# A change to a kernel

A Trainium2 kernel in raw Bass. Each change is traced through the code before it is run; then its result is given, and at the end why.

## The kernel

This version passes the check below. Parts that the changes do not touch are left out, as marked.

~~~python
from contextlib import ExitStack, contextmanager
import numpy as np
import concourse.bass as bass
from concourse import mybir
ALU = mybir.AluOpType
ACT = mybir.ActivationFunctionType
F32 = mybir.dt.float32
BF16 = mybir.dt.bfloat16
I32 = mybir.dt.int32
I16 = mybir.dt.int16
AX_X = mybir.AxisListType.X
P = 128
F = 128
TG = 4
GE = TG * P
R = 8
NBASIS = 4
UNROLL = 4
PEEL = 8
# ... lines 20 to 26 stand in the diff
UNIT_LAG = 10
CB = 3
CHUNK_STEPS = 8
class Step:
    def __init__(self, i, c, unroll=UNROLL):
        self.i, self.c, self.unroll = i, c, unroll
    def behind(self, n):
        return Step(self.i, self.c - n, self.unroll)
    def at(self, lag):
        return self.i * self.unroll + (self.c - lag)
    def use(self, slots, lag):
        return self.i * (self.unroll // slots) + (self.c - lag) // slots
    def slot(self, slots, lag):
        return (self.c - lag) % slots
    def live(self, lag, n, start=0):
        return not isinstance(self.i, int) or start <= self.c - lag < n
def run_steps(eng, n, tail, body, unroll=UNROLL, peel=PEEL):
    for c in range(peel):
        body(Step(0, c, unroll))
    with eng.Fori(0, (n - peel) // unroll) as i:
        for k in range(unroll):
            body(Step(i, peel + k, unroll))
    for c in range(n, n + tail):
        body(Step(0, c, unroll))
def run_span(eng, start, end, tail, body, peel=PEEL, unroll=UNROLL):
    for c in range(start, start + peel):
        body(Step(0, c, unroll))
    turns = (end - start - peel) // unroll
    if turns:
        with eng.Fori(0, turns) as i:
            for k in range(unroll):
                body(Step(i, start + peel + k, unroll))
    for c in range(end, end + tail):
        body(Step(0, c, unroll))
def need(eng, sem, value):
    if not isinstance(value, int) or value > 0:
        eng.wait_ge(sem, value)
def apart(eng, s_gate):
    eng.sem_inc(s_gate, 1)
class Chain:
    def __init__(self, eng, sem):
        self.eng, self.sem, self.n = eng, sem, 0
    def __call__(self, instruction):
        instruction.then_inc(self.sem, 1)
        self.n += 1
        self.eng.wait_ge(self.sem, self.n)
class Graph:
    def __init__(self, nc, ctx, N, E):
        self.N, self.E = N, E
        self.NBLK = -(-N // P)
        self.NBX = self.NBLK + 1
        self.NG = -(-(-(-E // GE)) // (2 * UNROLL)) * (2 * UNROLL)
        self.NT = self.NG * TG
        self.QP = self.NG // 4
        self.EQ = 4 * GE
        self.ELAST = E - (self.NG - 1) * GE
        self.NROWS = self.NBLK * P
        self.TRASH = self.NROWS
        assert 0 < self.ELAST <= GE and self.ELAST % TG == 0 and self.QP <= P
        assert self.NG >= max(64, self.NBLK) and self.NBLK % 2 == 0 and self.NBX % 3 == 0
        assert self.NROWS + P < PAD_DST
        fits = UNITS * (self.NG - UNIT_LAG) - self.NBX
        self.NA = fits // (UNITS + 2) // UNROLL * UNROLL
        self.NTA = self.NA * TG
        self.NMAIN = self.NA * GE // UNIT
        self.CLEAR = -(-(self.NBLK + 2) // (self.NA // TG)) * P
        self.NCLEAR = -(-(self.NROWS + 2 * P) // self.CLEAR)
        self.NACC = self.NCLEAR * self.CLEAR
        self.NCH = self.NBX // CB
        self.NEARLY = max(self.NCH // 3, self.NCH - TG * self.NCLEAR // CHUNK_STEPS)
        self.NLATE = self.NCH - self.NEARLY
        self.NLS = self.NLATE * CHUNK_STEPS
        assert 2 * CHUNK_STEPS <= self.NLS <= TG * self.NCLEAR
        self.NSET = self.NG - self.NA - UNIT_LAG
        self.NU = UNITS * self.NSET
        self.NFIX = self.NU - self.NMAIN
        assert self.NBX <= self.NFIX <= P and self.NMAIN <= 512 and self.NA >= 16
        self.acc_dram = [nc.dram_tensor(f"acc_dram{j}", [self.NACC, F], F32).ap() for j in range(TG)]
        self.split_dram = nc.dram_tensor("split_dram", [self.NBX * P, 3 * F], BF16).ap()
        self.rows_dram = nc.dram_tensor("rows_dram", [self.NG, 3, GE], BF16).ap()
        self.msg_dram = nc.dram_tensor("msg_dram", [self.NA * GE, F + 1], F32).ap()
        self.span_dram = nc.dram_tensor("span_dram", [2, self.NG], F32).ap()
        self.table_dram = [nc.dram_tensor(f"table_dram{k}", [self.NROWS * R, F], F32).ap() for k in range(2)]
# ... lines 110 to 116 stand in the diff
        self.rstd = sb("rstd", [P, NBX])
        self.shift = sb("shift", [P, NBX])
        self.cnt = sb("cnt", [P, NBX, R])
        self.src16 = sb("rcnt3", [P, max(NBX * 3 * R, self.EQ)], BF16)
        self.rcnt3 = self.src16[:, 0:NBX * 3 * R].rearrange("p (b r) -> p b r", r=3 * R)
        self.dstcol = sb("dstcol", [P, NT])
        self.local16 = sb("local16", [P, NT], BF16)
        self.srccol = sb("srccol", [P, NT])
        self.etcol = sb("etcol", [P, NT])
        self.base = sb("base", [P, NG], I32)
        self.base_f = sb("base_f", [P, NG])
        self.blk = sb("blk", [P, NG], I32)
        self.mask_hi = sb("mask_hi", [P, NG])
        self.mask_lo = sb("mask_lo", [P, NG])
        self.neg_nid = sb("neg_nid", [P, NG])
        self.nid_res = sb("nid_res", [P, NG])
        self.want = sb("want", [P, NG])
        self.ctl = sb("ctl", [P, 2], I32)
        self.ident = sb("ident", [P, P])
        self.part = sb("part", [P, 1])
        self.iota_r = sb("iota_r", [P, R])
        self.iota_c = sb("iota_c", [P, P, TG], BF16)
        self.eps = sb("eps", [P, 1])
        self.coef = sb("coef", [2, P], BF16)
        self.zero16 = sb("zero16", [1, 512], BF16)
        self.ones3 = sb("ones3", [P, P], BF16)
        self.bias3 = sb("bias3", [P, 512], BF16)
        self.pow2 = sb("pow2", [P, 1])
        self.dup_above = sb("dup_above", [P, 1])
        self.trash_row = sb("trash_row", [P, 1])
        self.w1 = sb("w1", [F, F])
        self.w2 = sb("w2", [F, F])
        self.b1c = sb("b1c", [F, 1])
        self.neg_b1 = sb("neg_b1", [F, 1])
        self.wrel = [sb(f"wrel{k}", [F, R * F]) for k in range(2)]
        self.wroot = [sb(f"wroot{k}", [F, F]) for k in range(2)]
        self.biasb = [sb(f"biasb{k}", [P, F]) for k in range(2)]
class Sorting:
    def __init__(self, nc, ctx, g):
        def sb(name, shape, dt=F32):
            return ctx.enter_context(nc.sbuf_tensor(name, shape, dt))
        self.unit_row = sb("unit_row", [P, g.NU], I32)
        self.unit_blk = sb("unit_blk", [P, g.NU], I32)
        self.unit_off = sb("unit_off", [P, g.NU])
        self.src_blk = sb("src_blk", [P, g.NTA], BF16)
        self.within = sb("within", [P, g.NTA], BF16)
        self.earlier = sb("earlier", [P, P], BF16)
# ... lines 164 to 166 left out
        self.s_cleared = nc.alloc_semaphore("s_cleared")
# ... lines 168 to 225 left out
def prepare(nc, g, so, x, src, dst, edge_type, W1, b1, W2, b2, basis, comp, root, bias):
    N, E, NG, NBLK, NBX, QP, EQ = g.N, g.E, g.NG, g.NBLK, g.NBX, g.QP, g.EQ
# ... lines 228 to 230 left out
    NR = 3
# ... lines 232 to 235 left out
    bounds = [0, PART * CB, 2 * PART * CB, NBX]
# ... lines 237 to 242 left out
    with ExitStack() as ctx:
        def sb(name, shape, dt=F32):
            return ctx.enter_context(nc.sbuf_tensor(name, shape, dt))
        def sem(name):
            return nc.alloc_semaphore(name)
# ... lines 248 to 250 left out
        spare = sb("spare", [P, max(EQ, g.NT)], I32)
        idt = spare[0:QP, 0:EQ]
# ... lines 253 to 266 left out
        iota_i = sb("iota_i", [P, R], I32)
        pow2_i = sb("pow2_i", [P, 1], I32)
        dst_i = spare[:, 0:g.NT]
# ... lines 270 to 273 left out
        one_lo = [spare[:, :].bitcast(BF16)[:, k * SLAB * LOW:(k + 1) * SLAB * LOW] for k in range(2)]
# ... lines 275 to 281 left out
        before = sb("before", [P, P])
# ... lines 283 to 287 left out
        room = spare[:, SLAB * LOW:]
# ... lines 289 to 299 left out
        comp_sb = [sb(f"comp_sb{k}", [P, R * NBASIS]) for k in range(2)]
        bn = sb("bn", [P, NBX, 6])
        bn_tmp = sb("bn_tmp", [P, NBX])
        h = [sb(f"h{k}", [P, CB, F]) for k in range(NH)]
        rest = [sb(f"rest{k}", [P, CB, F]) for k in range(NR)]
# ... lines 305 to 338 left out
        def _(sp):
# ... lines 340 to 352 left out
            def store_rows():
                sp.wait_ge(s_parts, 2)
                for half in range(3):
                    for s in range(4):
                        sp.dma_start(g.rows_dram[:, half, :].rearrange("(q s) e -> q s e", s=4)[:, s, :],
                                     (parts[:, half, :] if half < 2 else g.src16[0:QP, :])[:, s * GE:(s + 1) * GE]).then_inc(s_rows, 16)
# ... lines 359 to 372 left out
        def _(pool):
# ... lines 374 to 378 left out
            nc.gpsimd.iota(iota_i[:, :], [[1, R]], base=0, channel_multiplier=0).then_inc(s_iota, 1)
            nc.gpsimd.iota(first_i[:, :], [[P, NG]], base=0, channel_multiplier=0).then_inc(s_iota, 1)
            nc.gpsimd.iota(done_i[:, :], [[1, NG // 4], [0, 4]], base=1 - SETTLE // 4, channel_multiplier=0).then_inc(s_iota, 1)
# ... lines 382 to 387 left out
            for k in range(2):
                for r in range(R):
                    w = g.wrel[k][:, r * F:(r + 1) * F]
# ... lines 391 to 396 left out
        def _(act):
# ... lines 398 to 403 left out
            act.dma_start(g.w2[:, :], W2).then_inc(s_weights, 16)
            act.dma_start(b2b[:, :], b2.partition_broadcast(P)).then_inc(s_weights, 16)
            act.dma_start(g.w1[:, :], W1).then_inc(s_weights, 16)
            act.dma_start(g.b1c[:, :], b1.rearrange("(f a) -> f a", a=1)).then_inc(s_weights, 16)
            for k in range(2):
                act.dma_start(comp_sb[k][:, :], comp[k].rearrange("r b -> (r b)").partition_broadcast(P)).then_inc(s_weights, 16)
                act.dma_start(basis_sb[k][:, :, :], basis[k].rearrange("b i o -> i b o")).then_inc(s_weights, 16)
                act.dma_start(g.wroot[k][:, :], root[k]).then_inc(s_weights, 16)
# ... lines 412 to 422 left out
            def second_part(c):
                act.wait_ge(s_rest1, c + 1)
                nc.scalar.activation(split[c % NSP][:, :, 1, :], rest[c % NR][:, :, :], ACT.Copy).then_inc(s_part2, 1)
# ... lines 426 to 450 left out
        def _(pe):
            pe.wait_ge(s_iota, 9)
            def turn_ids(k):
                pe.wait_ge(s_idf, k + 1)
                for s in range(4):
                    need(pe, s_col, k * 4 + s - 3)
                    for j in range(TG):
                        ins = nc.tensor.transpose(g.bank[s][:, j * QP:(j + 1) * QP],
                                                  idf[k][:, s * GE + j:(s + 1) * GE:TG], g.ident[0:QP, 0:QP])
# ... lines 460 to 464 left out
            nc.tensor.matmul(g.bank[4][:, 0:F], neglog[:, :], g.w2[:, :], start=True, stop=True).then_inc(s_bsum, 1)
# ... lines 466 to 483 left out
        def _(dve):
            chain = Chain(dve, s_chain)
            v = nc.vector
            v.memset(g.xs[:, NBLK - 1:NBX, :], 0.0).then_inc(s_pads, 1)
            v.memset(ids[0][WIDE:QP, :], PAD_DST).then_inc(s_pads, 1)
            v.memset(ids[1][WIDE:QP, :], g.TRASH).then_inc(s_pads, 1)
            v.memset(ids[2][WIDE:QP, :], R).then_inc(s_pads, 1)
# ... lines 491 to 525 left out
            def third_part(c):
                dve.wait_ge(s_part2, c + 1)
                v.tensor_tensor(split[c % NSP][:, :, 2, :], rest[c % NR][:, :, :], split[c % NSP][:, :, 1, :],
                                ALU.subtract).then_inc(s_part3, 1)
            def split_chunks(c0, c1):
                for c in range(c0, c1):
                    need(dve, s_part3, c - NR + 1)
                    dve.wait_ge(s_part1, c + 1)
                    v.tensor_tensor(rest[c % NR][:, :, :], h[c % NH][:, :, :], split[c % NSP][:, :, 0, :],
# ... lines 535 to 571 left out
            def source_blocks():
                dve.wait_ge(s_col, 8)
                hi, top = spare[:, 0:NTA], spare[:, NTA:2 * NTA]
# ... lines 575 to 611 left out
            def fix_units():
# ... lines 613 to 618 left out
                chain(v.tensor_scalar(to_row, row, g.NA * GE - UNIT, None, ALU.min))
# ... lines 620 to 625 left out
                chain(v.tensor_scalar(to_blk, bin_i[:, 0:NFIX], NBX - 1, None, ALU.min))
# ... lines 627 to 630 left out
            def duplicates():
# ... lines 632 to 637 left out
                chain(v.memset(g.bias3[:, :], 0.0))
# ... lines 639 to 673 left out
            def biases():
                dve.wait_ge(s_bsum, 1)
                chain(v.tensor_tensor(bsum[:, :], g.bank[4][:, 0:F], b2b[:, :], ALU.add))
                for k in range(3):
                    chain(v.tensor_copy(bpart[k][:, :], bsum[:, :]))
                    chain(v.tensor_tensor(bsum[:, :], bsum[:, :], bpart[k][:, :], ALU.subtract))
                    for j in range(TG):
                        chain(v.tensor_copy(g.bias3[32 * k:32 * k + 1, j * F:(j + 1) * F], bpart[k][32 * k:32 * k + 1, :]))
# ... lines 682 to 731 left out
def filter_layer(nc, g, so, edge_attr, src):
    N, E, NG, NA, NBX = g.N, g.E, g.NG, g.NA, g.NBX
    NE = 4
    NTO = 4
    NU = 4
    HALF = TG // 2
    with ExitStack() as ctx:
        def sb(name, shape, dt=F32):
            return ctx.enter_context(nc.sbuf_tensor(name, shape, dt))
        def sem(name):
            return nc.alloc_semaphore(name)
        edges = [sb(f"edges{k}", [P, TG, F]) for k in range(NE)]
        rows = [sb(f"rows{k}", [2, GE], BF16) for k in range(NE)]
        low = [sb(f"low{k}", [P, 2, GE], BF16) for k in range(NE)]
# ... lines 746 to 753 left out
        edges_t = [sb(f"edges_t{k}", [F, GE]) for k in range(2)]
        log1p = [sb(f"log1p{k}", [F, GE]) for k in range(2)]
        soft = [sb(f"soft{k}", [F, GE]) for k in range(2)]
        factor = [sb(f"factor{k}", [P, GE]) for k in range(2)]
        same = [sb(f"same{k}", [P, TG, P]) for k in range(2)]
        flat = [same[k][:, :, :].rearrange("p j q -> p (j q)") for k in range(2)]
        one_hot = [flat[1].bitcast(BF16)[:, k * NBX * TG:(k + 1) * NBX * TG].rearrange("p (c j) -> p c j", j=TG) for k in range(2)]
        chosen = flat[0][:, 0:NBX * TG].rearrange("p (c j) -> p c j", j=TG)
# ... lines 762 to 765 left out
        types = [sb(f"types{k}", [P, TG, R], BF16) for k in range(2)]
        local = sb("local", [P, TG], BF16)
        dup = sb("dup", [P, TG])
        idx = [sb(f"idx{k}", [P, TG], I32) for k in range(NTO)]
# ... lines 770 to 772 left out
        counts = bank_s[:, 0:R]
        reduced = [bank_r[:, m * P:(m + 1) * P] for m in range(UNITS)]
        ranks = g.bank[6][:, 0:NBX]
# ... lines 776 to 813 left out
        def _(sp):
            def load_edges(s, k):
                need(sp, s_tr, s.at(NE - 1))
                if isinstance(s.i, int) and s.c == NG - 1 and g.ELAST < GE:
                    sp.dma_start(edges[k][0:g.ELAST // TG, :, :],
                                 edge_attr[(NG - 1) * GE:E, :].rearrange("(p j) f -> p j f", j=TG)).then_inc(s_edges[k], 16)
                else:
                    sp.dma_start(edges[k][:, :, :],
                                 edge_attr[bass.ds(s.at(0) * GE, GE), :].rearrange("(p j) f -> p j f", j=TG)).then_inc(s_edges[k], 16)
            def load_low(s, k):
                need(sp, s_hot, s.at(NE - 1))
                sp.dma_start(low[k][:, 0, :], g.rows_dram[bass.ds(s.at(0), 1), 1, :].rearrange("a e -> (a e)").partition_broadcast(P)).then_inc(s_rows[k], 16)
            def load_low_and_src(s, b, k):
# ... lines 827 to 830 left out
                sp.dma_start(low[k][:, :, :].rearrange("p h e -> p (h e)"),
# ... lines 832 to 845 left out
            def plain():
                def step(s):
                    if s.live(0, NA):
                        load_edges(s, s.slot(NE, 0))
                        load_low(s, s.slot(NE, 0))
                    if s.live(2, NA):
                        load_window(s)
                def clearing_step(s):
                    step(s)
                    clear(s.use(TG, 0), s.slot(TG, 0))
                def chunk_step(s):
                    m = s.use(CHUNK_STEPS, 0)
# ... lines 858 to 867 left out
            def adding(windows, start, peel):
                def step(s):
                    b = s.behind(start)
                    if s.live(0, NG, start):
# ... lines 872 to 875 left out
                        else:
# ... lines 877 to 880 left out
                            sp.dma_start(rows[k][:, :], g.rows_dram[bass.ds(s.at(0), 1), 0:2, :].rearrange("a h e -> (a h) e")).then_inc(s_rows[k], 16)
                            sp.dma_start(low[k][:, 1, :],
# ... lines 883 to 892 left out
                    if windows.own and s.live(UNIT_LAG, NA + g.NSET, NA):
# ... lines 894 to 898 left out
                        for m in range(UNITS):
                            row = sp.value_load(so.unit_row[0:1, bass.ds(b.at(UNIT_LAG) * UNITS + m, 1)], min_val=0, max_val=NA * GE - UNIT)
# ... lines 901 to 917 left out
        def _(pe):
            def turn_edges(s):
                need(pe, s_edges[s.slot(NE, 0)], s.use(NE, 0) * 16 + 16)
# ... lines 921 to 924 left out
            def first_layer(s, two_banks):
                need(pe, s_trc, s.at(1) + 1)
                need(pe, s_soft, s.at(2) if two_banks else s.at(1))
                nc.tensor.matmul(bank_z[s.slot(2, 1) if two_banks else 0][:, :], g.w1[:, :], edges_t[s.slot(2, 1)][:, :],
                                 start=True, stop=True).then_inc(s_z, 1)
            def second_layer(s):
# ... lines 931 to 933 left out
                nc.tensor.matmul(bank_e[:, :], g.ones3[0:96, :], g.bias3[0:96, :], start=True, stop=True)
                for j in range(TG):
                    ins = nc.tensor.matmul(bank_e[:, j * F:(j + 1) * F], soft[k][:, j * P:(j + 1) * P], g.w2[:, :],
                                           start=False, stop=True, skip_group_check=True)
                ins.then_inc(s_e, 1)
            def spread(s, windows, two_banks):
# ... lines 940 to 944 left out
                with windows.passes(pe) as w:
                    q = windows.number(s.at(2), w)
                    pe.wait_ge(s_hot, q + 1)
                    pe.wait_ge(s_win[s.slot(NE, 2)], windows.number(s.use(NE, 2), w) * 16 + 16)
# ... lines 949 to 958 left out
                    for j in range(TG):
                        ins = nc.tensor.matmul(counts, to_node[k][:, :, j], types[k][:, j, :], start=j == 0, stop=j == TG - 1)
# ... lines 961 to 982 left out
            def adding(windows, start, peel):
                def step(s):
                    b = s.behind(start)
# ... lines 986 to 989 left out
                    if s.live(2, NG, start) and not windows.own:
                        need(pe, s_rows[s.slot(NE, 2)], s.use(NE, 2) * 32 + 32)
                        need(pe, s_hot, windows.number(s.at(2)))
                        nc.tensor.matmul(bank_r[:, :], g.coef[0:2, :], rows[s.slot(NE, 2)][0:2, :],
# ... lines 994 to 1006 left out
                    if windows.own and s.live(UNIT_LAG + 2, NA + g.NSET, NA):
                        lag = UNIT_LAG + 2
                        need(pe, s_unit[b.slot(NU, lag)], b.use(NU, lag) * (16 * UNITS) + 16 * UNITS)
# ... lines 1010 to 1022 left out
        def _(act):
# ... lines 1024 to 1059 left out
            def plain():
                def step(s):
# ... lines 1062 to 1067 left out
                    if s.live(2, NA):
                        need(act, s_sc[s.slot(NTO, 2)], s.use(NTO, 2) * (16 * TG))
# ... lines 1070 to 1072 left out
                def chunk_step(s):
                    step(s)
                    if s.slot(CHUNK_STEPS, 0) == 0:
                        chunk_first(s.use(CHUNK_STEPS, 0))
                    if s.slot(CHUNK_STEPS, 0) == 2:
                        chunk_second(s.use(CHUNK_STEPS, 0))
                run_span(act, 0, g.NLS, 0, chunk_step, CHUNK_STEPS, CHUNK_STEPS)
                run_span(act, g.NLS, NA, 4, step, 0)
            def adding(windows, start, peel):
                def step(s):
                    b = s.behind(start)
# ... lines 1084 to 1115 left out
        def _(dve):
# ... lines 1117 to 1119 left out
            def edge_hot(s):
                k = s.slot(2, 2)
                need(dve, s_rows[s.slot(NE, 2)], s.use(NE, 2) * 16 + 16)
                need(dve, s_pass, s.at(3))
                v.tensor_scalar(to_edge[k][:, :, :].rearrange("p a b -> p (a b)"), low[s.slot(NE, 2)][:, 0, :],
                                g.want[:, bass.ds(s.at(2), 1)], None, ALU.is_equal).then_inc(s_hot, 1)
            def type_hot(s):
                k = s.slot(2, 2)
                four = bass.ds(s.at(2) * TG, TG)
                v.tensor_tensor(types[k][:, :, :], g.etcol[:, four].unsqueeze(2).to_broadcast([P, TG, R]),
                                g.iota_r[:, :].unsqueeze(1).to_broadcast([P, TG, R]), ALU.is_equal)
# ... lines 1131 to 1153 left out
            def plain():
                def step(s):
# ... lines 1156 to 1164 left out
                    if s.live(2, NA):
                        need(dve, s_rank, s.at(2) + 1)
                        v.tensor_tensor(chosen[:, :, :], one_hot[s.slot(2, 2)][:, :, :],
                                        ranks.unsqueeze(2).to_broadcast([P, NBX, TG]), ALU.mult).then_inc(s_sel, 1)
                    if s.live(1, NA):
                        v.tensor_tensor(one_hot[s.slot(2, 1)][:, :, :], g.iota_c[:, 0:NBX, :],
                                        so.src_blk[:, bass.ds(s.at(1) * TG, TG)].unsqueeze(1).to_broadcast([P, NBX, TG]),
# ... lines 1172 to 1177 left out
                    if s.live(2, NA):
# ... lines 1179 to 1182 left out
                        v.tensor_tensor(idx[s.slot(NTO, 2)][:, :], place[:, :], so.within[:, bass.ds(s.at(2) * TG, TG)],
                                        ALU.add).then_inc(s_idx, 1)
                def chunk_step(s):
                    step(s)
                    if s.slot(CHUNK_STEPS, 0) == 1:
                        chunk_remainder(s.use(CHUNK_STEPS, 0))
                    if s.slot(CHUNK_STEPS, 0) == 3:
                        chunk_third(s.use(CHUNK_STEPS, 0))
                run_span(dve, 0, g.NLS, 0, chunk_step, CHUNK_STEPS, CHUNK_STEPS)
                run_span(dve, g.NLS, NA, 4, step, 0)
            def add_unit(b, m):
# ... lines 1194 to 1196 left out
                at = dve.value_load(so.unit_blk[0:1, bass.ds(b.at(lag) * UNITS + m, 1)], min_val=0, max_val=NBX - 1)
# ... lines 1198 to 1200 left out
            def adding(windows, start, peel):
                def step(s):
                    b = s.behind(start)
# ... lines 1204 to 1223 left out
                    if s.live(1, NG, start):
                        k = s.slot(2, 1)
                        loads = 16 if windows.own else 32
                        need(dve, s_rows[s.slot(NE, 1)], s.use(NE, 1) * loads + loads)
                        need(dve, s_total, b.at(2))
                        v.tensor_tensor(same[k][:, :, :], low[s.slot(NE, 1)][:, 1, :].bitcast(I16).rearrange("q (p j) -> q j p", j=TG),
                                        g.srccol[:, bass.ds(s.at(1) * TG, TG)].unsqueeze(2).to_broadcast([P, TG, P]),
                                        ALU.is_equal).then_inc(s_same, 1)
                    if s.live(4, NG, start):
# ... lines 1233 to 1238 left out
                        v.tensor_tensor(idx[k][:, :], dup[:, :], g.srccol[:, bass.ds(s.at(4) * TG, TG)],
                                        ALU.max).then_inc(s_idx, 1)
                    if windows.own and s.live(UNIT_LAG + 1, NA + g.NSET, NA):
                        lag = UNIT_LAG + 1
                        need(dve, s_unit[b.slot(NU, lag)], b.use(NU, lag) * (16 * UNITS) + 16 * UNITS)
# ... lines 1244 to 1291 left out
        def _(pool):
            def plain():
                def step(s):
# ... lines 1295 to 1298 left out
                    for j in range(TG):
                        apart(pool, g.gate)
                        pool.indirect_dma_start(g.msg_dram[:, :], bass.IndirectOffsetOnAxis(ap=idx[k][:, j:j + 1], axis=0),
                                                total[k][:, j, :], None).then_inc(s_sc[k], 16)
                run_span(pool, 0, NA, 0, step)
            def adding(start):
                pool.wait_ge(so.s_cleared, 16 * TG * g.NCLEAR)
                def step(s):
                    k = s.slot(NTO, 0)
                    need(pool, s_idx, s.at(0) + 1)
                    for j in range(TG):
                        need(pool, s_sc[j], s.at(0) * 16)
                        apart(pool, g.gate)
                        pool.indirect_dma_start(g.acc_dram[j][:, :], bass.IndirectOffsetOnAxis(ap=idx[k][:, j:j + 1], axis=0),
# ... lines 1313 to 1320 left out
def make_table(nc, g, hacc):
    NBLK = g.NBLK
    HL = 2
    ML = HL + 2
    with ExitStack() as ctx:
        def sb(name, shape, dt=F32):
            return ctx.enter_context(nc.sbuf_tensor(f"{name}_0", shape, dt))
        def sem(name):
            return nc.alloc_semaphore(f"{name}_0")
        NST = 4
        h = [sb(f"th{k}", [P, F]) for k in range(2)]
        h_t = [sb(f"th_t{k}", [F, P]) for k in range(2)]
        made = [sb(f"made{k}", [P, R * F]) for k in range(NST)]
# ... lines 1334 to 1357 left out
        table = g.table_dram[0].rearrange("(b p r) f -> b p (r f)", p=P, r=R)
        wrel, wroot, biasb = g.wrel[0], g.wroot[0], g.biasb[0]
        block = ctx.enter_context(nc.Block())
        HALF = R * F // 2
# ... lines 1362 to 1369 left out
        def _(act):
            def step(s):
# ... lines 1372 to 1381 left out
                if s.live(ML, NBLK):
                    need(act, s_mm, s.at(ML) + 1)
                    need(act, s_out[s.slot(NST, ML)], s.use(NST, ML) * 16)
                    nc.scalar.activation(made[s.slot(NST, ML)][:, 0:HALF], g.bank[2 + s.slot(2, ML)][:, :], ACT.Copy)
                    nc.scalar.activation(made[s.slot(NST, ML)][:, HALF:], g.bank[4 + s.slot(2, ML)][:, :], ACT.Copy).then_inc(s_right, 1)
                if s.live(HL, NBLK):
# ... lines 1388 to 1390 left out
                    nc.scalar.activation(h_t[k][:, :], g.bank[k][:, 0:P], ACT.Copy).then_inc(s_trc, 1)
            blocks(act, step)
        @block.tensor
        def _(pe):
            def step(s):
                if s.live(ML, NBLK):
# ... lines 1397 to 1400 left out
                    nc.tensor.matmul(g.bank[2 + k][:, :], h_t[k][:, :], wrel[:, 0:HALF], start=True, stop=True)
                    nc.tensor.matmul(g.bank[4 + k][:, :], h_t[k][:, :], wrel[:, HALF:], start=True, stop=True)
                    nc.tensor.matmul(g.bank[6 + k][:, 0:F], h_t[k][:, :], wroot[:, :], start=True, stop=True).then_inc(s_mm, 1)
# ... lines 1404 to 1410 left out
        def _(dve):
# ... lines 1412 to 1414 left out
            chain(v.tensor_scalar(seg[:, :], g.srccol[:, :], float(R), None, ALU.mult))
            chain(v.tensor_tensor(seg[:, :], seg[:, :], g.etcol[:, :], ALU.add))
            chain(v.tensor_scalar(g.srccol[:, :], seg[:, :], float(g.NROWS * R - 1), None, ALU.min))
            def step(s):
                k0, k1, km = s.slot(2, 0), s.slot(2, 1), s.slot(2, ML)
                if s.live(0, NBLK):
                    for loaded in (s_sums, s_sums2):
                        need(dve, loaded[s.slot(4, 0)], s.use(4, 0) * (8 * TG) + 8 * TG)
                    v.tensor_reduce(added[k0][:, :], sums[s.slot(4, 0)][:, :, :].rearrange("p j f -> p f j"), AX_X, ALU.add).then_inc(s_added, 1)
                if s.live(ML, NBLK):
                    need(dve, s_mm, s.at(ML) + 1)
                    v.tensor_tensor(one(hacc, s.at(ML)), g.bank[6 + km][:, 0:F], biasb[:, :], ALU.add).then_inc(s_own, 1)
                if s.live(0, NBLK):
                    need(dve, s_added, s.at(0) + 1)
                    v.tensor_tensor(one(g.xs, s.at(0)), one(g.xs, s.at(0)), added[k0][:, :], ALU.add).then_inc(s_x, 1)
                if s.live(1, NBLK):
                    need(dve, s_std, s.at(1) + 1)
                    v.reciprocal(rstd[k1][:, :], rstd[k1][:, :]).then_inc(s_rstd, 1)
                if s.live(0, NBLK):
                    need(dve, s_x, s.at(0) + 1)
                    apart(dve, g.gate)
                    v.bn_stats(bn[k0][:, :], one(g.xs, s.at(0))).then_inc(s_bn, 1)
                if s.live(1, NBLK):
                    need(dve, s_h, s.at(2))
                    need(dve, s_rstd, s.at(1) + 1)
                    v.scalar_tensor_tensor(shift[k1][:, :], norm[k1][:, 0:1], -1.0, rstd[k1][:, :], ALU.mult, ALU.mult).then_inc(s_shift, 1)
                if s.live(0, NBLK):
                    need(dve, s_shift, s.at(1))
                    need(dve, s_bn, s.at(0) + 1)
                    apart(dve, g.gate)
                    v.bn_aggr(norm[k0][:, :], bn[k0][:, :]).then_inc(s_var, 1)
            blocks(dve, step)
        @block.gpsimd
        def _(pool):
            def step(s):
                if s.live(0, NBLK):
                    need(pool, s_added, s.at(3))
                    for j in range(TG // 2, TG):
                        pool.dma_start(sums[s.slot(4, 0)][:, j, :], g.acc_dram[j][bass.ds(s.at(0) * P, P), :]).then_inc(s_sums2[s.slot(4, 0)], 16)
            blocks(pool, step)
        @block.sync
        def _(sp):
            SL = ML + 3
            def step(s):
                if s.live(0, NBLK):
                    need(sp, s_added, s.at(3))
                    for j in range(TG // 2):
                        sp.dma_start(sums[s.slot(4, 0)][:, j, :], g.acc_dram[j][bass.ds(s.at(0) * P, P), :]).then_inc(s_sums[s.slot(4, 0)], 16)
                if s.live(SL, NBLK):
                    k = s.slot(NST, SL)
                    need(sp, s_right, s.at(SL) + 1)
                    sp.dma_start(table[bass.ds(s.at(SL), 1)].rearrange("a p c -> (a p) c"), made[k][:, :]).then_inc(s_out[k], 16)
            blocks(sp, step, SL)
            for k in range(NST):
                sp.wait_ge(s_out[k], 16 * len(range(k, NBLK, NST)))
def convolve(nc, g, hacc, which, out):
# ... lines 1471 to 1480 stand in the diff
    with ExitStack() as ctx:
        def sb(name, shape, dt=F32):
            return ctx.enter_context(nc.sbuf_tensor(f"{name}_{which}", shape, dt))
        def sem(name):
            return nc.alloc_semaphore(f"{name}_{which}")
        idx = [sb(f"cidx{k}", [P, TG], I32) for k in range(NGA)]
        got = [sb(f"got{k}", [P, TG, F]) for k in range(NGA)]
        local = sb("clocal", [P, TG], BF16)
# ... lines 1489 to 1512 stand in the diff
        s_pass = sem("c_pass")
        s_sum = sem("c_sum")
        if weigh:
            s_rows = [sem(f"c_rows{k}") for k in range(4)]
            s_dst = sem("c_dst")
            s_low = sem("c_low")
            s_hot = sem("c_hot")
            s_rate = sem("c_rate")
            s_by_type = sem("c_by_type")
            s_weight = sem("c_weight")
            s_counts = sem("c_counts")
            s_h = sem("u_h")
            s_tr = sem("u_tr")
            s_trc = sem("u_trc")
            s_mm = sem("u_mm")
            s_left = sem("u_left")
            s_right = sem("u_right")
            s_own = sem("u_own")
            s_nodes = sem("u_nodes")
            s_made = [sem(f"u_made{k}") for k in range(2)]
            table2 = g.table_dram[1].rearrange("(b p r) f -> b p (r f)", p=P, r=R)
            wrel, wroot, biasb = g.wrel[1], g.wroot[1], g.biasb[1]
            bank_t, bank_left, bank_right, bank_own = g.bank[4], g.bank[5], g.bank[6], g.bank[7]
        else:
            s_out = sem("u_out")
        block = ctx.enter_context(nc.Block())
        def one(ap, at):
            return ap[:, bass.ds(at, 1), :].rearrange("p a f -> p (a f)")
        def settled_sums(t):
            return 2 * min(4 * t + SETTLE, NG) if isinstance(t, int) else t * 8 + 2 * SETTLE
        def block_step(now, lag):
            return weigh and now.slot(4, lag) == 0 and now.live(lag, 4 * NBLK)
        if weigh:
            @block.sync
            def _(sp):
                def load_rows(s):
                    k = s.slot(4, 0)
                    need(sp, s_dst, s.at(3))
                    sp.dma_start(rows[k][:, :], g.rows_dram[bass.ds(s.at(0), 1), 0:2, :].rearrange("a h e -> (a h) e")).then_inc(s_rows[k], 16)
                def load_low(s):
                    k = s.slot(4, 0)
                    need(sp, s_hot, s.at(3))
                    sp.dma_start(low[k][:, :], g.rows_dram[bass.ds(s.at(0), 1), 1, :].rearrange("a e -> (a e)").partition_broadcast(P)).then_inc(s_rows[k], 16)
                def store_table(t, k, used):
                    need(sp, s_left, t + 1)
                    need(sp, s_right, t + 1)
                    sp.dma_start(table2[bass.ds(t, 1)].rearrange("a p c -> (a p) c"), made[k][:, :]).then_inc(s_made[k], 16)
                def settled():
                    def step(now):
                        if now.live(0, NG):
                            load_low(now)
                        if block_step(now, OUT0):
                            store_table(now.use(4, OUT0), now.slot(8, OUT0) // 4, None)
                    run_steps(sp, NG, TAIL, step, LONG, LATE)
                def finish():
                    own = sp.value_load(g.ctl[0:1, 0:1], min_val=0, max_val=1)
                    with sp.If(own):
                        run_steps(sp, NG, 0, load_low, LONG, HEAD)
                    with sp.Else():
                        run_steps(sp, NG, 0, load_rows, LONG, HEAD)
                    for_blocks(sp, NBLK, store_table)
                for_order(sp, g, settled, None, finish)
                for k in range(2):
                    sp.wait_ge(s_made[k], 16 * (NBLK // 2))
        else:
            @block.sync
            def _(sp):
                rest = g.N - (NBLK - 1) * P
                def settled():
                    def store(t):
                        need(sp, s_sum, settled_sums(t))
                        sp.dma_start(out[bass.ds(t * P, P), :], one(g.xs, t)).then_inc(s_out, 16)
                    whole = min(NBLK - 1, (NG - SETTLE) // 4)
                    with sp.Fori(0, whole) as t:
                        store(t)
                    for t in range(whole, NBLK - 1):
                        store(t)
                def finish():
                    sp.wait_ge(s_sum, 2 * NG)
                    own = sp.value_load(g.ctl[0:1, 0:1], min_val=0, max_val=1)
                    with sp.If(own):
                        sp.wait_ge(s_sum, 2 * NG)
                    with sp.Else():
                        sp.wait_ge(s_sum, 2 * NG * NBLK + 1)
                    with sp.Fori(0, NBLK - 1) as t:
                        sp.dma_start(out[bass.ds(t * P, P), :], one(g.xs, t)).then_inc(s_out, 16)
                for_order(sp, g, settled, None, finish)
                need(sp, s_sum, 2 * NG)
                sp.dma_start(out[(NBLK - 1) * P:g.N, :], g.xs[0:rest, NBLK - 1, :]).then_inc(s_out, 16)
                sp.wait_ge(s_out, 16 * NBLK)
        @block.gpsimd
        def _(pool):
            def step(s):
                k = s.slot(NGA, 0)
                need(pool, s_idx, s.at(0) + 1)
# ... lines 1608 to 1614 stand in the diff
            def turn(t):
                need(pe, s_h, t + 1)
                need(pe, s_trc, t)
                nc.tensor.transpose(bank_t[:, 0:P], h[:, :], g.ident[:, :]).then_inc(s_tr, 1)
            def multiply(t):
                need(pe, s_trc, t + 1)
                need(pe, s_left, t)
                need(pe, s_right, t)
                need(pe, s_own, t)
                nc.tensor.matmul(bank_left[:, :], h_t[:, :], wrel[:, 0:HALF], start=True, stop=True)
                nc.tensor.matmul(bank_right[:, :], h_t[:, :], wrel[:, HALF:], start=True, stop=True)
                nc.tensor.matmul(bank_own[:, 0:F], h_t[:, :], wroot[:, :], start=True, stop=True).then_inc(s_mm, 1)
            def program(windows, settled=False):
                def step(now):
                    s = now.behind(AHEAD)
                    if weigh and s.live(1, NG):
                        k = s.slot(2, 1)
                        need(pe, s_by_type, s.at(1) * 2)
                        if not windows.own:
                            nc.tensor.matmul(rates, g.zero16[0:1, 0:P], g.zero16[0:1, 0:TG * 3 * R], start=True, stop=True)
                        with windows.passes(pe) as w:
                            pe.wait_ge(s_hot, windows.number(s.at(1), w) + 1)
                            for j in range(TG):
                                ins = nc.tensor.matmul(rates[:, j * 3 * R:(j + 1) * 3 * R], to_edge[k][:, :, j], win[k][:, :],
                                                       start=windows.own, stop=True, skip_group_check=not windows.own)
                            ins.then_inc(s_rate, 1)
                    if weigh and s.live(0, NG) and not windows.own:
                        need(pe, s_rows[s.slot(4, 0)], s.use(4, 0) * 16 + 16)
                        need(pe, s_hot, windows.number(s.at(0)))
# ... lines 1644 to 1650 stand in the diff
                        with windows.passes(pe) as w:
                            pe.wait_ge(s_share, windows.number(s.at(3), w) + 1)
                            for j in range(TG):
                                ins = nc.tensor.matmul(window[k], share[k][:, j, :], got[ka][:, j, :], start=j == 0, stop=j == TG - 1)
                            ins.then_inc(s_pass, 1)
                    if settled and block_step(now, TR0):
                        turn(now.use(4, TR0))
                    if settled and block_step(now, MM0):
                        multiply(now.use(4, MM0))
                run_steps(pe, NG, TAIL if settled else AHEAD + 3, step, LONG, LATE if settled else HEAD)
            def finish():
                def body(t, k, used):
                    turn(t)
                    multiply(t)
                for_blocks(pe, NBLK, body)
            if weigh:
                for_order(pe, g, lambda: program(Windows(g, True), True), program, finish)
            else:
                for_windows(pe, g, program)
        @block.scalar
        def _(act):
            def rectify(t):
                need(act, s_tr, t)
                nc.scalar.activation(h[:, :], one(hacc, t), ACT.Relu).then_inc(s_h, 1)
            def copy_turned(t):
                need(act, s_tr, t + 1)
                need(act, s_mm, t)
                nc.scalar.activation(h_t[:, :], bank_t[:, 0:P], ACT.Copy).then_inc(s_trc, 1)
            def copy_right(t, k, used):
                need(act, s_mm, t + 1)
                need(act, s_made[k], used * 16)
                nc.scalar.activation(made[k][:, HALF:], bank_right[:, :], ACT.Copy).then_inc(s_right, 1)
            def program(windows, settled=False):
                share_lag = 2 if windows.own else 3
                def step(now):
                    s = now.behind(AHEAD)
                    if now.live(0, NG):
                        need(act, s_pass, windows.number(now.at(NGA - 1)))
                        nc.scalar.activation(idx[now.slot(NGA, 0)][:, :], g.srccol[:, bass.ds(now.at(0) * TG, TG)], ACT.Copy).then_inc(s_idx, 1)
                    if s.live(share_lag, NG):
                        k = s.slot(2, share_lag)
                        if weigh:
                            need(act, s_weight, s.at(share_lag) + 1)
                        if windows.own:
                            need(act, s_pass, s.at(share_lag + 1))
                        with windows.passes(act) as w:
                            act.wait_ge(s_node, windows.number(s.at(share_lag), w) + 1)
# ... lines 1698 to 1701 left out
                    if settled and block_step(now, H0):
                        need(act, s_sum, settled_sums(now.use(4, H0)))
                        rectify(now.use(4, H0))
                    if settled and block_step(now, TRC0):
                        copy_turned(now.use(4, TRC0))
                    if settled and block_step(now, MADE0):
                        copy_right(now.use(4, MADE0), now.slot(8, MADE0) // 4, now.use(8, MADE0))
                run_steps(act, NG, TAIL if settled else AHEAD + 3, step, LONG, LATE if settled else HEAD)
# ... lines 1710 to 1725 left out
        def _(dve):
            v = nc.vector
            def rate_window(windows, s, w):
# ... lines 1729 to 1733 left out
                if windows.own:
                    v.tensor_scalar(to_edge[k][:, :, :].rearrange("p a b -> p (a b)"), low[s.slot(4, 1)][:, :],
# ... lines 1736 to 1742 left out
            def copy_left(t, k, used):
                need(dve, s_mm, t + 1)
                need(dve, s_made[k], used * 16)
                v.tensor_copy(made[k][:, 0:HALF], bank_left[:, :]).then_inc(s_left, 1)
                need(dve, s_nodes, t)
                v.tensor_tensor(own_part[:, :], bank_own[:, 0:F], biasb[:, :], ALU.add).then_inc(s_own, 1)
                need(dve, s_own, t + 1)
                v.tensor_tensor(one(g.xs, t), one(g.xs, t), own_part[:, :], ALU.add).then_inc(s_nodes, 1)
            def program(windows, settled=False):
                def step(now):
                    s = now.behind(AHEAD)
                    if weigh and s.live(2, NG):
                        four = bass.ds(s.at(2) * TG, TG)
                        v.tensor_tensor(types[:, :, :], g.etcol[:, four].unsqueeze(2).to_broadcast([P, TG, R]),
                                        g.iota_r[:, :].unsqueeze(1).to_broadcast([P, TG, R]), ALU.is_equal).then_inc(s_by_type, 1)
                        dve.wait_ge(s_rate, windows.number(s.at(1)))
                        need(dve, s_by_type, s.at(2) * 2 + 1)
                        v.tensor_tensor(by_type[:, :, :].rearrange("p j (t r) -> p j t r", t=3),
                                        rates.rearrange("p (j t r) -> p j t r", j=TG, t=3),
                                        types[:, :, :].unsqueeze(2).to_broadcast([P, TG, 3, R]), ALU.mult).then_inc(s_by_type, 1)
                        need(dve, s_by_type, s.at(2) * 2 + 2)
                        apart(dve, g.gate)
                        v.tensor_reduce(g.etcol[:, four], by_type[:, :, :], AX_X, ALU.add).then_inc(s_weight, 1)
                    if weigh and s.live(1, NG):
                        if windows.own:
                            need(dve, s_rows[s.slot(4, 1)], s.use(4, 1) * 16 + 16)
# ... lines 1769 to 1793 left out
                    if settled and block_step(now, MADE0):
                        copy_left(now.use(4, MADE0), now.slot(8, MADE0) // 4, now.use(8, MADE0))
                if not windows.own:
                    v.engine_nop().then_inc(s_sum, 1)
                run_steps(dve, NG, TAIL if settled else AHEAD + 4, step, LONG, LATE if settled else HEAD)
            if weigh:
# ... lines 1800 to 1802 left out
                chain(v.tensor_copy(rest[:, :, :], g.cnt[:, :, :]))
                for k in range(3):
                    part = g.rcnt3[:, :, k * R:(k + 1) * R]
                    chain(v.tensor_copy(part, rest[:, :, :]))
                    if k < 2:
                        chain(v.tensor_tensor(rest[:, :, :], rest[:, :, :], part, ALU.subtract))
# ... lines 1809 to 1811 left out
def gnn_kernel(nc, x, src, dst, edge_attr, edge_type, W1, b1, W2, b2,
               basis1, comp1, root1, bias1, basis2, comp2, root2, bias2, out):
    with ExitStack() as ctx:
# ... lines 1815 to 1820 left out
        hacc = ctx.enter_context(nc.sbuf_tensor("hacc", [P, g.NBX, F], F32))
        make_table(nc, g, hacc)
        for which in range(2):
            convolve(nc, g, hacc, which, out)
# ... lines 1825 to 1842 left out
~~~

## The check

Each version is built for the chip and then run in the instruction-level simulator with its race detector on. The run must end, and the outputs must be finite and agree with the reference within bounds. A version can fail by a data race, a semaphore race, a deadlock, NaN or inf, wrong values, a read of memory that it has not written, or a refusal by the build. The simulator fills memory that was never written with NaN and refuses most reads of bytes that still belong to an earlier tile. The race detector takes semaphore waits and drains, with what follows from them, as order. Queue order serves between TensorE's matmuls and transposes, except in the row-tile case below; on another engine it does not order a compute instruction's write after an earlier compute instruction's read, whatever the distance. It also counts as data races, when nothing orders them, two engines on one PSUM bank and 32-partition quadrant, reads included; two matmuls from different row tiles of one tiling mode into one bank and quadrant; and two Pool instructions in which different Q7 cores both read or both write the same 16 partitions, the cores being counted from each operand's start partition. A wait on an engine's compute instruction covers its earlier compute instructions. Most reads of SBUF or PSUM bytes last written under another tensor's name are refused, padding included.

## Change 1, to the kernel above

~~~diff
--- before.py
+++ after.py
@@ -20,7 +20,8 @@
 LOG2 = float(np.float32(np.log(2.0)))
 EPS = 1e-5
 PAD_DST = 16383
-NGA = 8
+NGA = 16
+PAIR = 2
 SETTLE = 32
 UNIT = 2 * P
 UNITS = 4
@@ -110,7 +111,7 @@
         self.bank = [ctx.enter_context(nc.psum_tensor(f"bank{k}", [P, 512], F32)) for k in range(8)]
         def sb(name, shape, dt=F32):
             return ctx.enter_context(nc.sbuf_tensor(name, shape, dt))
-        self.s_got = [nc.alloc_semaphore(f"c_got{k}") for k in range(NGA)]
+        self.s_got = [nc.alloc_semaphore(f"c_got{k}") for k in range(NGA // PAIR)]
         self.gate = nc.alloc_semaphore("gate")
         NBX, NT, NG = self.NBX, self.NT, self.NG
         self.xs = sb("xs", [P, NBX, F])
@@ -1471,10 +1472,10 @@
     NG = g.NG
     sums = hacc if which == 0 else g.xs
     weigh = which == 0
-    AHEAD = 1
-    LONG, HEAD = 8, 16
-    LATE = 56
-    H0, TR0, TRC0, MM0, MADE0, OUT0 = (SETTLE + 7 + k for k in range(6))
+    AHEAD = NGA - 4
+    LONG, HEAD = NGA, NGA
+    LATE = 4 * NGA
+    H0, TR0, TRC0, MM0, MADE0, OUT0 = (SETTLE + AHEAD + 6 + k for k in range(6))
     NBLK = g.NBLK
     TAIL = max(AHEAD + 4, OUT0 + 4 * (NBLK - 1) + 1 - NG) if weigh else AHEAD + 4
     HALF = R * F // 2
@@ -1489,24 +1490,24 @@
         to_node = [sb(f"cto_node{k}", [P, P, TG], BF16) for k in range(2)]
         share = [sb(f"share{k}", [P, TG, P]) for k in range(2)]
         if weigh:
-            rows = [sb(f"crows{k}", [2, GE], BF16) for k in range(4)]
             low = [sb(f"clow{k}", [P, GE], BF16) for k in range(4)]
+            rows = [low[k][0:2, :] for k in range(4)]
             to_edge = [sb(f"cto_edge{k}", [P, P, TG], BF16) for k in range(2)]
-            rest = sb("crest", [P, g.NBX, R])
             lower = [sb(f"lower{k}", [P, 3 * R], BF16) for k in range(2)]
             win = [sb(f"cwin{k}", [P, 3 * R], BF16) for k in range(2)]
-            types = sb("ctypes", [P, TG, R])
-            by_type = sb("by_type", [P, TG, 3 * R])
-            h = sb("uh", [P, F])
-            h_t = sb("uh_t", [F, P])
-            made = [sb(f"umade{k}", [P, R * F]) for k in range(2)]
-            own_part = sb("uown", [P, F])
+            spare = g.bias3[:, :].bitcast(F32)
+            types = spare[:, 0:TG * R].rearrange("p (j r) -> p j r", r=R)
+            by_type = spare[:, TG * R:4 * TG * R].rearrange("p (j r) -> p j r", r=3 * R)
+            h, h_t = g.w1, g.w2
+            made = [g.wrel[0], sb("umade", [P, R * F])]
+            rest = made[1][:, 0:g.NBX * R].rearrange("p (b r) -> p b r", r=R)
+            own_part = g.wroot[0]
         bank_r, bank_w = g.bank[0], g.bank[1]
         window = [g.bank[2 + k][:, 0:F] for k in range(2)]
         rates = bank_w[:, 0:TG * 3 * R]
         s_idx = sem("c_idx")
         s_got = g.s_got
-        got_before = which * (NG // NGA) * (16 * TG)
+        got_before = which * (NG // NGA) * (16 * TG * PAIR)
         s_local = sem("c_local")
         s_node = sem("c_node")
         s_share = sem("c_share")
@@ -1608,7 +1609,7 @@
                 for j in range(TG):
                     apart(pool, g.gate)
                     pool.indirect_dma_start(got[k][:, j, :], None, g.table_dram[which][:, :],
-                                            bass.IndirectOffsetOnAxis(ap=idx[k][:, j:j + 1], axis=0)).then_inc(s_got[k], 16)
+                                            bass.IndirectOffsetOnAxis(ap=idx[k][:, j:j + 1], axis=0)).then_inc(s_got[k // PAIR], 16)
             run_steps(pool, NG, 0, step, LONG, HEAD)
         @block.tensor
         def _(pe):
@@ -1644,7 +1645,7 @@
                         nc.tensor.matmul(bank_r[:, :], g.coef[0:2, :], rows[s.slot(4, 0)][0:2, :], start=True, stop=True).then_inc(s_dst, 1)
                     if s.live(3, NG):
                         k, ka = s.slot(2, 3), s.slot(NGA, 3)
-                        need(pe, s_got[ka], s.use(NGA, 3) * (16 * TG) + 16 * TG + got_before)
+                        need(pe, s_got[ka // PAIR], s.use(NGA, 3) * (16 * TG * PAIR) + 16 * TG * PAIR + got_before)
                         if windows.own:
                             need(pe, s_sum, s.at(4) * 2)
                         apart(pe, g.gate)
~~~

### Trace

1. The hunks, in order.
 - NGA goes from 8 to 16 and PAIR=2 is new. This touches `cidx`, `got` and their slots.
 - `s_got` becomes NGA//PAIR = 8 semaphores, each shared by two slots.
 - AHEAD goes 1→12, LONG 8→16, HEAD stays 16, LATE goes 56→64. H0..OUT0 become 50,51,52,53,54,55 (formerly 39..44).
 - `rows` becomes a view of `low`. `types` and `by_type` are views of `g.bias3`. `h` and `h_t` become `g.w1` and `g.w2`. `made[0]` is `g.wrel[0]`, `rest` is a view of `made[1]`, `own_part` is `g.wroot[0]`.
 - `got_before` is scaled by PAIR.
 - The Pool increment targets `s_got[k // PAIR]`.
 - The PE wait is scaled to 128 per round of 16.

2. Paired semaphore. Groups 0 and 1 add 4·16 each to `s_got[0]`, so group 0 waits for 128, meaning both. Can group 16 supply part of that count? Its index waits for `now.at(NGA - 1)` = 1 on `s_pass`, which follows PE's wait of 128. Group 1 also asks 128, which is already met. Group 17 needs pass 2. In a middle round, groups 32 and 33 ask 3·128, and group 48 needs pass 33. No foreign increment can fill a count.

3. Can waiting for the partner starve PE? Group 14 needs group 15 gathered, and its index asks for pass 0. Group 16 needs group 17, which asks for pass 2, long past. The gathers close.

4. `got_before` for `which`=1 is (NG//16)·128 = 8·NG. Each semaphore receives two groups per 16 groups, 64 each, so the totals agree if NG is a multiple of 16. The constructor rounds NG only to 8. E is not printed, so divisibility stays open. `NG` near 128 is only a guess; 128 itself divides.

5. Loop bounds. PE's deepest group lag is AHEAD+3 = 15 and DVE's is 16. With HEAD=16 the first looped step gives groups 1 and 0, so no negative index arises. `use(16, 3)` advances by 16//16 = 1 per turn, and `use(8, MADE0)` by 2. LATE=64 is at or above OUT0=55. All of these hold.

6. Settled sums. ACT at step 50+4t asks for 2(4t+32) on `s_sum`. Sums trail by AHEAD+4 = 16 steps, so at DVE step 50+4t there are 35+4t groups summed. At AHEAD=1 the same slack of three existed, at 39+4t. The wait is met.

7. New storage names.
 - `types` fills 32 fp32 columns and `by_type` 96, inside the 256 of `bias3`. Both are written before reading in the printed DVE step.
 - `w1`, `w2` and `bias3` have printed readers only in the preparation and the filter.
 - `wrel[0]` and `wroot[0]` are read by `make_table`, whose block closes before this one.
 - `rest` takes columns 0 to NBX·8 of `made[1]`. DVE alone uses it, through `chain`, before its left-half copies.
 - `rows` puts two partitions into `low[k]`. Own mode loads only `low`, the other mode only `rows`, in the printed `finish` branches.

8. Space per partition. `got` adds 8·2048 bytes and `cidx` 8·16. The removals are `crows` 4·1024, `by_type` and `types` 512, `uh`, `uh_t` and `uown` 1536, one `umade` 4096, and `crest` NBX·32. Growth is about 3 KiB. The full total cannot be formed.

9. What does the larger AHEAD do to work that is not behind it? In the settled SP step the order is `if now.live(0, NG): load_low(now)`, then `store_table(...)`. `load_low` uses `now`, not `now.behind(AHEAD)`, and asks `need(sp, s_hot, s.at(3))` = c−3 at step c. There are still four `low` slots. DVE handles row group g under `s.live(1, NG)`, i.e. at its step g+AHEAD+1 = g+13. SP step c therefore needs group c−4, which DVE reaches at its step c+9. With AHEAD=1 that was step c−2.

10. Can DVE always run that far beyond SP? `copy_left(t)` is at DVE step MADE0+4t = 54+4t, with `need(dve, s_made[k], used * 16)`, k = t%2 and used = t//2.
 - t=0, step 54: asks 0.
 - t=1, step 58: asks 0.
 - t=2, step 62: asks `s_made[0]` ≥ 16.
 The only increment of `s_made[0]` towards that is the store of t=0, at SP step OUT0 = 55.

11. SP up to that store. Step 53 asks `s_hot` ≥ 50, step 54 asks ≥ 51, step 55 asks ≥ 52, all before the store in step 55. DVE by step 62 has treated row groups up to 62−13 = 49, so `s_hot` is 50. Group 50 comes in DVE step 63 and group 51 in step 64, both behind the blocked step-62 copy. SP stays in step 54 for `s_hot` 51, while DVE stays in step 62 for `s_made[0]` 16.

12. Could another line release either? The `s_hot` increment of `rate_window` is partly unprinted. Its operand `low[s.slot(4, 1)]`, the wait `s_rows[s.slot(4, 1)]` and PE's wait `windows.number(s.at(1), w) + 1` fix it to one per group at lag 1. Hoisting is impossible, since VectorE is a strict FIFO by the Trainium skill's page "TensorE: Matmul & The Clock Gate". `now.live(0, NG)` cannot skip the SP loads, as NG ≥ 64 exceeds 55. ACT's `copy_right` waits on the same `s_made`. Both SP steps are peeled (below 64), so no loop arithmetic alters them.

13. The same arithmetic with the earlier constants: the t=0 store at SP step 44 asked for group 40, made at DVE step 42, while DVE's copy for t=2 was at step 51. No cycle stood there; the new lag creates it.

14. Weighing. `for_order` chooses the settled path, and its body is left out. With destinations in order, the case this path serves, the cycle is met on every schedule. Divisibility of NG and the space total are only open points. The forecast is a hang in the first convolution between SP and DVE.

Verdict before the run: it deadlocks (chance of passing: 7 in 100).

### Result

The version deadlocked.

~~~text
DeadlockException: Deadlock detected!
simulate(): machine quiescent with 11 timeline(s) still parked — deadlock:
  Core 0: SP waits for DVE, DVE waits for SP.
  The program has branches, so an instruction said to be still to come may never run.
  Core 0: SP is stuck at I-14725 (DMACopy, kernel.py:1556): c_hot_0 (Sem234) is 50 and must be >= 51. DVE I-26035 (TensorScalarPtr, kernel.py:1742) would add 1, but comes 16 instructions after I-26001, where DVE is stuck; 93 more instructions would add to it.
  Core 0: DVE is stuck at I-26001 (TensorCopy, kernel.py:1747): u_made0_0 (Sem247) is 0 and must be >= 16. SP I-14730 (DMACopy, kernel.py:1560) would add 16, but comes 3 instructions after I-14725, where SP is stuck; 8 more instructions would add to it.
  Core 0: ACT is stuck at I-19810 (Activation, kernel.py:1683): u_made0_0 (Sem247) is 0 and must be >= 16. SP I-14730 (DMACopy, kernel.py:1560) would add 16, but comes 3 instructions after I-14725, where SP is stuck; 8 more instructions would add to 
~~~

## Trying a fix

Step 11 holds: `c_hot_0` at 50 and short of 51 parks SP ahead of its first table store, and `u_made0_0` at 0 parks DVE. ACT is a follower. The unshifted `load_low(now)` needs the shift that `AHEAD` gave its reader.

~~~diff
--- before.py
+++ after.py
@@ -1561,6 +1561,7 @@
                 def settled():
                     def step(now):
-                        if now.live(0, NG):
-                            load_low(now)
+                        ahead = now.behind(AHEAD - 1)
+                        if ahead.live(0, NG):
+                            load_low(ahead)
                         if block_step(now, OUT0):
                             store_table(now.use(4, OUT0), now.slot(8, OUT0) // 4, None)
~~~

SP step c now loads group c-11 and needs DVE step c-2, while DVE step c needs the load of SP step c-2, as with `AHEAD` 1. The first store follows group 44, whose wait for 41 is met at DVE step 53, before the copy in step 62. `TAIL` covers the last eleven loads, and the peel of 64 keeps indices positive. Open risks are the space total, divisibility of `NG` by 16, and left-out readers of the aliased tensors. Chance of passing: 85 in 100.

The patched version passed the check.

The pass confirms that both queues now get through the settled tables and that the space total and the count totals hold; the patched version was not run on a chip. The patch cures the fault and adds no wait. Each load still waits for the same count of `s_hot`, and only its place among the stores of the queue moves. The patch keeps sixteen slots, the paired semaphores and the aliased storage, whose hunks were not tested alone. Giving `store_table` its own queue would be another place to mend; that was not tried.

## Why change 1 failed

The rule comes from the code: each queue passes its waits in order, so a load placed before a store holds that store back, and a cycle of such waits never clears. The Trainium skill's page "Debugging Trainium Hangs" lists an unsatisfiable set of semaphore waits as a hang cause, so a chip would hang too (not run). `AHEAD` = 1 protected the same SP lines before, as step 13 shows.

The trace in hindsight. The forecast of the hang was right. Steps 9 to 11 decided it and hold, as does step 13's comparison with `AHEAD` = 1.

Step 14's claim about when the settled path is taken rested on the left-out body of `for_order`; the result shows that path running. Step 4's "near 128" for `NG` was a guess, and step 8's growth of about 3 KiB depends on an unprinted `NBX`. The program was built and simulated, so space did not refuse it. The patched version keeps the paired semaphores, the storage views and the same `got_before`, and its pass supports steps 2 to 7 for the branches that the run took. No second fault showed.

To carry over. When a change raises the lag of one engine's pipeline steps, list every step, on any engine, that still runs on the undelayed counter. For each, compute the consumer's step that frees its buffer, and check that the consumer meets no wait for a later increment of that same queue first.
